# A change to a kernel

A Trainium2 kernel in raw Bass. Each change is traced through the code before it is run; then its result is given, and at the end why.

## The inputs

From the reference program:

~~~python
kernel_name = 'mk_vit_tower_d1_tok_img4096_r4_139fcb'
~~~

The reference program's inputs, by name, type and shape:

~~~text
x: float32 [16, 128, 64, 2]
L0_tok_log_dt: float32 [128]
L0_tok_B: float32 [128, 64, 2]
L0_tok_inv_A_real: float32 [128, 64]
L0_tok_A_imag: float32 [128, 64]
L0_attn_wq: float32 [1024, 1024]
L0_attn_wk: float32 [1024, 1024]
L0_attn_wv: float32 [1024, 1024]
L0_attn_wo: float32 [1024, 1024]
L0_ffn_qweight_t: int8 [1024, 1024]
L0_ffn_wscale: float32 [1024]
L0_ffn_bias: float32 [1024]
~~~

## The kernel

This version passes the check below. Parts that the changes do not touch are left out, as marked.

~~~python
from contextlib import ExitStack
import concourse.bass as bass
from concourse import mybir
F32 = mybir.dt.float32
F16 = mybir.dt.float16
BF16 = mybir.dt.bfloat16
I32 = mybir.dt.int32
I8 = mybir.dt.int8
ALU = mybir.AluOpType
ACT = mybir.ActivationFunctionType
AX_X = mybir.AxisListType.X
P = 128
TWO_PI = 6.283185307179586
LOG2E = 1.4426950408889634
LN2_HI, LN2_LO = 0.693145751953125, 1.42860682030941723e-06
PI2_HI, PI2_MID, PI2_LO = 6.28125, 0.0019350051879882812, 3.0199159819567e-07
ROUND = 12582912.0
SIN_SCALE = 6.2831850
EPS = 1e-5
# ... lines 20 to 25 stand in the diff
    chain(dve.tensor_scalar(k, x, LOG2E, ROUND, ALU.mult, ALU.add))
    chain(dve.tensor_scalar(k, k, ROUND, -126.0, ALU.subtract, ALU.max))
    chain(dve.tensor_scalar(k, k, 127.0, None, ALU.min))
    chain(dve.scalar_tensor_tensor(out=r, in0=k, scalar=-LN2_HI, in1=x, op0=ALU.mult, op1=ALU.add))
    chain(dve.scalar_tensor_tensor(out=r, in0=k, scalar=-LN2_LO, in1=r, op0=ALU.mult, op1=ALU.add))
    chain(dve.tensor_scalar(r, r, -0.35, 0.35, ALU.max, ALU.min))
    chain(dve.tensor_scalar(p, r, 1.0 / 5040, None, ALU.mult))
    for c in (1.0 / 720, 1.0 / 120, 1.0 / 24, 1.0 / 6, 0.5, 1.0):
        chain(dve.scalar_tensor_tensor(out=p, in0=p, scalar=c, in1=r, op0=ALU.add, op1=ALU.mult))
    chain(dve.tensor_scalar(k, k, 127.0, 8388608.0, ALU.add, ALU.mult))
    chain(dve.tensor_copy(k_int, k))
    chain(dve.tensor_copy(two_k, k_int.bitcast(F32)))
def vit_block(nc, x, log_dt, B, inv_A_real, A_imag, wq, wk, wv, wo, w8, wscale, bias, consts, out):
    NB, H, N, _ = x.shape
    L = out.shape[2]
    NA = L // P
    HALF = L // 2
    HEADS, HD = 32, 32
    WAVES = HEADS // 4
    HC = 16
    NCH = H // HC
    assert (NB * NA, H, 2 * N, HEADS * HD) == (P, P, P, L)
    k_dram = nc.dram_tensor("k_dram", (NB * NA, H, P), F32, kind="Internal").ap()
    with ExitStack() as ctx:
        def sb(name, shape, dt=F32, c=ctx):
            return c.enter_context(nc.sbuf_tensor(name, shape, dt))
        def sem(name):
            return ctx.enter_context(nc.semaphore(name))
        cst = sb("cst", [P, C_COLS])
        ident = cst[:, C_IDENT:C_IDENT + P]
# ... lines 56 to 59 left out
        identb = sb("identb", [P, P], BF16)
        unscale = sb("unscale", [P, 4])
        consts_in = sem("consts_in")
        with ExitStack() as s1:
            def tb(name, shape, dt=F32):
                return s1.enter_context(nc.sbuf_tensor(name, shape, dt))
            params_in, x_in = sem("params_in"), sem("x_in")
            chain_s = sem("chain_s")
            small_act = sem("small_act")
            small_rdy = sem("small_rdy")
            dup_rdy = sem("dup_rdy")
            tr_full, tr_taken = sem("tr_full"), sem("tr_taken")
            expo_rdy, mag_rdy = sem("expo_rdy"), sem("mag_rdy")
            ang_rdy, sin_rdy, f2_rdy = sem("ang_rdy"), sem("sin_rdy"), sem("f2_rdy")
            f1a_rdy, f1b_rdy = sem("f1a_rdy"), sem("f1b_rdy")
            k_full, k_taken = sem("k_full"), sem("k_taken")
            k_stored = [sem("k_stored0"), sem("k_stored1")]
# ... lines 77 to 98 left out
            ps_t = s1.enter_context(nc.psum_tensor("ps_t", [P, 4, 4, P], F32))
            ps_k = s1.enter_context(nc.psum_tensor("ps_k", [P, 4, 4, P], F32))
# ... lines 101 to 114 left out
            block = s1.enter_context(nc.Block())
# ... lines 116 to 130 left out
            def _(dve):
# ... lines 132 to 141 left out
                chain(dve.tensor_copy(identb[:], ident))
# ... lines 143 to 153 left out
                chain(dve.tensor_scalar(s(7), s(7), ROUND, None, ALU.subtract))
                for part in (PI2_HI, PI2_MID, PI2_LO):
                    chain(dve.scalar_tensor_tensor(out=s(6), in0=s(7), scalar=-part, in1=s(6),
# ... lines 157 to 168 left out
                chain(dve.tensor_scalar(s(11), s(11), ROUND, None, ALU.subtract))
                chain(dve.tensor_tensor(s(12), frac, s(11), ALU.subtract))
# ... lines 171 to 173 left out
                chain(dve.tensor_scalar(s(15), s(15), ROUND, None, ALU.subtract))
                chain(dve.tensor_tensor(s(14), s(14), s(15), ALU.subtract))
# ... lines 176 to 180 left out
                chain(dve.tensor_scalar(k1[:], k1[:], ROUND, None, ALU.subtract))
                chain(dve.tensor_tensor(ang1[:], ang1[:], k1[:], ALU.subtract))
                dve.sem_inc(small_rdy, 1)
                dve.wait_ge(x_in, 16)
                for part in range(2):
                    for r in range(2):
                        dve.tensor_copy(xd[:, part, :, :, r], xn[:, :, :, part]).then_inc(dup_rdy, 1)
# ... lines 188 to 194 left out
                chain(dve.tensor_tensor(s(18), s(0), s(1), ALU.subtract))
# ... lines 196 to 204 left out
                chain(dve.tensor_tensor(s(0), s(1), s(0), ALU.subtract))
# ... lines 206 to 216 left out
                chain(dve.tensor_tensor(t1[:], t1[:], mg1[:], ALU.subtract))
# ... lines 218 to 226 left out
                def angles(q):
                    if q >= 2:
                        dve.wait_ge(f2_rdy, q - 1)
                    for h in range(HC):
                        last = dve.tensor_scalar(ang[:, q % 2, h], steps, frac_row[:, q * HC + h:q * HC + h + 1],
                                                 quarter, ALU.mult, ALU.add)
                    chain(last)
                    chain(dve.tensor_scalar(rnd[:], ang[:, q % 2], ROUND, ROUND, ALU.add, ALU.subtract))
                    dve.tensor_tensor(ang[:, q % 2], ang[:, q % 2], rnd[:], ALU.subtract).then_inc(ang_rdy, 1)
                angles(0)
                for q in range(NCH):
                    if q + 1 < NCH:
                        angles(q + 1)
                    hs = slice(q * HC, q * HC + HC)
# ... lines 241 to 249 left out
            def _(pool):
                pool.wait_ge(tr_taken, len(groups))
                for q in range(NCH):
                    hs = slice(q * HC, q * HC + HC)
# ... lines 254 to 262 left out
            def _(act):
                act.wait_ge(small_rdy, 2)
                act.activation(w1[:, 12], w1[:, 12], ACT.Sin, scale=SIN_SCALE).then_inc(small_act, 1)
                act.activation(w1[:, 13], w1[:, 13], ACT.Sin, scale=SIN_SCALE).then_inc(small_act, 1)
                act.activation(ang1[:], ang1[:], ACT.Sin, scale=SIN_SCALE).then_inc(small_act, 1)
                act.activation(mg1[:], mg1[:], ACT.Exp).then_inc(small_act, 1)
                for g, (a, b) in enumerate(groups):
                    act.wait_ge(tr_full, g + 1)
                    act.activation(rows[:, a:b], ps_t[:, g % 4, 0:b - a], ACT.Copy).then_inc(tr_taken, 1)
                def evacuate(q):
                    for g in range(q * HC // 4, (q + 1) * HC // 4):
# ... lines 274 to 276 left out
                        act.activation(kst[:, g % 2], ps_k[:, g % 4], ACT.Copy).then_inc(k_taken, 1)
                for q in range(NCH):
                    hs = slice(q * HC, q * HC + HC)
# ... lines 280 to 282 left out
                    act.activation(ang[:, q % 2], ang[:, q % 2], ACT.Sin, scale=SIN_SCALE).then_inc(sin_rdy, 1)
# ... lines 284 to 287 left out
            def _(pe):
                pe.wait_ge(consts_in, 16)
                for g, (a, b) in enumerate(groups):
# ... lines 291 to 300 left out
                    for t in range(a, b):
                        last = pe.transpose(ps_t[:, g % 4, t - a], source(t), ident)
                    last.then_inc(tr_full, 1)
                for q in range(NCH):
# ... lines 305 to 307 left out
                    for h in range(HC):
# ... lines 309 to 313 left out
                        last = pe.matmul(o, f1b[:, h].rearrange("p c a -> p (c a)"), mag[:, q * HC + h], start=False, stop=True)
                        if h % 4 == 3:
                            last.then_inc(k_full, 1)
        wh = sb("wh", [P, 4, NA, L], F16)
        wl = sb("wl", [P, 4, NA, L], F16)
        wf = sb("wf", [P, NA, L], BF16)
        with ExitStack() as s2:
            def tb(name, shape, dt=F32):
                return s2.enter_context(nc.sbuf_tensor(name, shape, dt))
# ... lines 323 to 329 left out
            ps_w = s2.enter_context(nc.psum_tensor("ps_w", [P, 8, 4, P], F32))
            w_in = [sem(f"w_in{r}") for r in range(RING)]
            w8_in = sem("w8_in")
            chain_w = sem("chain_w")
            max_rdy, all_rdy, scale_rdy = sem("max_rdy"), sem("all_rdy"), sem("scale_rdy")
            wt_full, wt_high, wt_taken = sem("wt_full"), sem("wt_high"), sem("wt_taken")
            w8_rdy = sem("w8_rdy")
# ... lines 337 to 341 left out
            block = s2.enter_context(nc.Block())
# ... lines 343 to 354 left out
            def _(dve):
# ... lines 356 to 360 left out
                def largest(m):
                    for j in range(NA):
                        arrived(dve, m, j)
                        last = dve.tensor_reduce(mx[:, m, j:j + 1], nat[:, slot(m, j)], AX_X, ALU.max,
                                                 apply_absolute_value=True)
                    chain(last)
# ... lines 367 to 376 left out
                def low(m):
                    for hf in range(2):
                        for k in range(NA):
                            g = 2 * NA * m + NA * hf + k
                            dve.wait_ge(wt_high, g + 1)
                            dve.scalar_tensor_tensor(out=wl[:, m, k, hf * HALF:(hf + 1) * HALF],
                                                     in0=ps_w[:, g % 8].rearrange("p j c -> p (j c)"), scalar=wscl[:, m:m + 1],
                                                     in1=wh[:, m, k, hf * HALF:(hf + 1) * HALF],
                                                     op0=ALU.mult, op1=ALU.subtract).then_inc(wt_taken, 1)
                for m in range(4):
                    largest(m)
                    power(m)
                    low(m)
# ... lines 390 to 396 left out
            def _(act):
                for m in range(4):
                    act.wait_ge(scale_rdy, m + 1)
                    for hf in range(2):
                        for k in range(NA):
                            g = 2 * NA * m + NA * hf + k
                            act.wait_ge(wt_full, g + 1)
                            act.activation(wh[:, m, k, hf * HALF:(hf + 1) * HALF], ps_w[:, g % 8].rearrange("p j c -> p (j c)"), ACT.Copy,
                                           scale=wscl[:, m:m + 1]).then_inc(wt_high, 1)
                    if m == 1:
                        act.wait_ge(w8_in, 16)
                        act.activation(wf[:].rearrange("p k n -> p (k n)"), w8s[:].rearrange("p k n -> p (k n)").bitcast(I8), ACT.Copy).then_inc(w8_rdy, 1)
                act.wait_ge(w8_rdy, 1)
            @block.tensor
            def _(pe):
                for m in range(4):
                    for hf in range(2):
                        for j in range(4):
                            arrived(pe, m, 4 * hf + j)
                        for k in range(NA):
                            g = 2 * NA * m + NA * hf + k
                            if g >= 8:
                                pe.wait_ge(wt_taken, g - 7)
                            for j in range(4):
                                last = pe.transpose(ps_w[:, g % 8, j], nat[:, slot(m, 4 * hf + j), k * P:(k + 1) * P], ident)
                            last.then_inc(wt_full, 1)
        kl = sb("kl", [P, L])
        hb = sb("hb", [P, L])
# ... lines 425 to 434 stand in the diff
        q8t = ot[:, 1].bitcast(BF16)
        wsc, bia = sb("wsc", [P, L]), sb("bia", [P, L])
        negmax = sb("negmax", [P, 2, 4])
        rden = sb("rden", [P, 2, 4])
        coef = sb("coef", [P, 5])
        st = sb("st", [P, 2, 24])
        sti = sb("sti", [P, 2], I32)
        quant = sb("quant", [P, 3])
# ... lines 443 to 449 stand in the diff
        masked, den_rdy = sem("masked"), sem("den_rdy")
# ... lines 451 to 460 stand in the diff
        x2_rdy, hbias_rdy, q8_rdy = sem("x2_rdy"), sem("hbias_rdy"), sem("q8_rdy")
        q8_full, q8_taken = sem("q8_full"), sem("q8_taken")
        f_full, f_taken, out_rdy = sem("f_full"), sem("f_taken"), sem("out_rdy")
        def need(eng, s, value):
            if not isinstance(value, int) or value > 0:
                eng.wait_ge(s, value)
        def head(w, j):
            return 16 * (w // 4) + 4 * j + w % 4
        def hs_(t, hf):
            return t[:, hf * HALF:(hf + 1) * HALF]
        k_rows = k_dram.rearrange("(c a) h s -> c h a s", a=NA)
        def batch_of(ap, b):
            return ap[b] if isinstance(b, int) else ap[bass.ds(b, 1)].rearrange("o h a s -> (o h) a s")
        def out_of(b):
            return out[b] if isinstance(b, int) else out[bass.ds(b, 1)].rearrange("o h l -> (o h) l")
        block = ctx.enter_context(nc.Block())
        @block.sync
        def _(sp):
            sp.dma_start(wsc[:], wscale.rearrange("(o n) -> o n", o=1).to_broadcast([P, L])).then_inc(rows_in, 16)
            sp.dma_start(bia[:], bias.rearrange("(o n) -> o n", o=1).to_broadcast([P, L])).then_inc(rows_in, 16)
            def load_kernel(b):
                need(sp, x_full, 2 * b)
                sp.dma_start(kl[:].rearrange("p (a s) -> p a s", s=P), batch_of(k_rows, b)).then_inc(kl_in, 16)
            def load_residual(b):
                need(sp, stored, 16 * b)
# ... lines 486 to 491 left out
            def iteration(i, prev=True, after=True):
                if after:
                    load_kernel(i + 2)
                if prev:
                    store(i - 1)
                load_residual(i)
            iteration(0, prev=False)
            with sp.Fori(1, NB - 2) as i:
                iteration(i)
            iteration(NB - 2, after=False)
            iteration(NB - 1, after=False)
# ... lines 503 to 514 left out
        def _(dve):
            N1, N2 = 14, 17
            class Links:
                def __init__(self, s, base):
                    self.s, self.at = s, base
                def __call__(self, ins):
                    ins.then_inc(self.s, 1)
                    self.at = self.at + 1
                    dve.wait_ge(self.s, self.at)
# ... lines 524 to 532 left out
            def statistics(link, which, src):
                for hf in range(2):
                    last = dve.bn_stats(st[:, which, 6 * hf:6 * hf + 6], hs_(src, hf))
                link(last)
# ... lines 537 to 542 left out
            def norm1(b):
                dve.wait_ge(kl_in, 16 * (b + 1))
                link = Links(dch1, b * N1)
                r = statistics(link, 0, kl)
                dve.tensor_scalar(kl[:], kl[:], st[:, 0, 12:13], r, ALU.subtract, ALU.mult).then_inc(x_rdy, 1)
            def norm2a(b):
                link = Links(dch, b * N2)
                dve.wait_ge(op_taken, 2 * b + 2)
                statistics(link, 1, hb)
            def norm2b(b):
                link = Links(dch, b * N2 + 14)
                r = columns(1)[7]
                dve.tensor_scalar(tmp[:], hb[:], st[:, 1, 12:13], r, ALU.subtract, ALU.mult).then_inc(x2_rdy, 1)
                dve.wait_ge(x2_rdy, b + 1)
                link(dve.tensor_reduce(quant[:, 0:1], tmp[:], AX_X, ALU.max, apply_absolute_value=True))
                link(dve.tensor_scalar(quant[:, 1:2], quant[:, 0:1], 1.0 / 127.0, None, ALU.mult))
                dve.tensor_scalar(quant[:, 2:3], quant[:, 1:2], 1e-12, None, ALU.max).then_inc(quant_c, 1)
                dve.wait_ge(quant_c, b + 1)
                dve.reciprocal(quant[:, 2:3], quant[:, 2:3]).then_inc(quant_r, 1)
            def quantise(b):
                link = Links(dch, b * N2 + 16)
# ... lines 564 to 574 stand in the diff
                dve.scalar_tensor_tensor(out=d3[:, :, 0], in0=s3[:, :, 0], scalar=c, in1=t3[:, :, 1],
                                         op0=ALU.mult, op1=ALU.subtract)
                dve.scalar_tensor_tensor(out=d3[:, :, 1], in0=s3[:, :, 1], scalar=c, in1=t3[:, :, 0],
                                         op0=ALU.mult, op1=ALU.add).then_inc(done, 1)
            def mask_and_max(i, w):
                dve.wait_ge(s_full, WAVES * i + w + 1)
                s4 = sc[:, w % 2]
                dve.tensor_tensor(s4, s4, mask.unsqueeze(1).to_broadcast([P, 4, P]), ALU.add).then_inc(masked, 1)
                dve.wait_ge(masked, WAVES * i + w + 1)
# ... lines 584 to 597 stand in the diff
                                         op0=ALU.mult, op1=ALU.mult).then_inc(f_taken, 1)
                dve.wait_ge(f_taken, 2 * b + hf + 1)
                if hf == 0:
                    dve.wait_ge(hbias_rdy, b + 1)
                last = dve.tensor_tensor(hs_(hb, hf), hs_(hb, hf), hs_(tmp, hf), ALU.add)
                if hf == 1:
                    last.then_inc(out_rdy, 1)
            def residual(b, hf):
                if hf == 0:
                    dve.wait_ge(h_in, 16 * (b + 1))
                dve.wait_ge(op_full, 2 * b + hf + 1)
                dve.scalar_tensor_tensor(out=hs_(hb, hf), in0=pj[:, hf], scalar=coef[:, 4:5], in1=hs_(hb, hf),
                                         op0=ALU.mult, op1=ALU.add).then_inc(op_taken, 1)
            dve.wait_ge(rows_in, 32)
            for m, sc_ in ((0, HD ** -0.5 / X_SCALE), (1, 1.0 / X_SCALE)):
                for r, t in enumerate((cosine, sine)):
                    dve.tensor_scalar(coef[:, 2 * m + r:2 * m + r + 1], t, unscale[:, m:m + 1], sc_,
# ... lines 615 to 674 stand in the diff
            with dve.Fori(1, NB - 2) as i:
                iteration(i)
            iteration(NB - 2, after=False)
            iteration(NB - 1, nxt=False, after=False)
            norm2a(NB - 1)
            norm2b(NB - 1)
            quantise(NB - 1)
            ffn_out(NB - 1, 0)
# ... lines 683 to 691 stand in the diff
                if q:
                    need(act, q8_rdy, b - 1)
# ... lines 694 to 827 stand in the diff
                        turn(i, step - 1)
# ... lines 829 to 895 stand in the diff
    import numpy as _np
    import concourse.bacc as _bacc
    from concourse import mybir as _mybir
    from concourse.bass_utils import run_bass_kernel_spmd as _run
    nc = _bacc.Bacc("TRN2", target_bir_lowering=False, num_devices=1)
    arrays, args = {}, []
    for name in _INS:
        a = _np.ascontiguousarray(inputs[name])
        if a.dtype == _np.int8:
            a = a.view(_np.int32)
        arrays[f"in_{name}"] = a
        args.append(nc.dram_tensor(f"in_{name}", a.shape, _mybir.dt.from_np(a.dtype), kind="ExternalInput").ap())
    cst = _np.zeros((128, C_COLS), _np.float32)
    cst[:, C_IDENT:C_IDENT + 128] = _np.eye(128)
    cst[:, C_MASK:C_MASK + 128] = _np.triu(_np.full((128, 128), MASKED), 1)
# ... lines 911 to 920 left out
~~~

## The check

Each version is built for the chip and then run in the instruction-level simulator with its race detector on. The run must end, and the outputs must be finite and agree with the reference within bounds. A version can fail by a data race, a semaphore race, a deadlock, NaN or inf, wrong values, a read of memory that it has not written, or a refusal by the build. The simulator fills memory that was never written with NaN and refuses most reads of bytes that still belong to an earlier tile.

## Change 1, to the kernel above

~~~diff
--- before.py
+++ after.py
@@ -20,6 +20,7 @@
 MASKED = -1e30
 X_SCALE = 256.0
 W_TOP = 16384.0
+P_SCALE = 16384.0
 V_SHIFT = 2.0 ** -11
 C_IDENT, C_MASK, C_STEP, C_COS, C_SIN, C_QUARTER, C_COLS = 0, 128, 256, 384, 385, 386, 392
 def exp_steps(dve, chain, x, k, r, p, two_k, k_int):
@@ -425,10 +426,11 @@
         tmp = sb("tmp", [P, L])
         xth, xtl = sb("xth", [P, NA, P], F16), sb("xtl", [P, NA, P], F16)
         qr, kr = sb("qr", [P, L]), sb("kr", [P, L])
-        qt, kt = sb("qt", [P, NA, P]), sb("kt", [P, NA, P])
-        v = sb("v", [P, HEADS, HD + 1])
+        qt, kt = sb("qt", [P, 2, NA, P], F16), sb("kt", [P, 2, NA, P], F16)
+        vh = sb("vh", [P, HEADS, HD + 1], F16)
+        vl = sb("vl", [P, HEADS, HD], F16)
         pr = sb("pr", [P, 2, 4, P])
-        pt = sb("pt", [P, 2, 4, P])
+        pt = sb("pt", [P, 2, 2, 4, P], F16)
         o = sb("o", [P, HEADS, HD])
         ot = sb("ot", [P, 2, NA, P], F16)
         q8 = ot[:, 0].bitcast(BF16)
@@ -443,7 +445,7 @@
         pj = ctx.enter_context(nc.psum_tensor("pj", [P, 2, HALF], F32))
         sc = ctx.enter_context(nc.psum_tensor("sc", [P, 2, 4, P], F32))
         ptp = ctx.enter_context(nc.psum_tensor("ptp", [P, 2, 4, P], F32))
-        ops = ctx.enter_context(nc.psum_tensor("ops", [P, 2, HALF], F32))
+        ops = ctx.enter_context(nc.psum_tensor("ops", [P, 2, 4, P], F32))
         rows_in, ready3, coef_rdy = sem("rows_in"), sem("ready3"), sem("coef_rdy")
         kl_in, h_in, stored = sem("kl_in"), sem("h_in"), sem("stored")
         dch, dch1, quant_c, quant_r = sem("dch"), sem("dch1"), sem("quant_c"), sem("quant_r")
@@ -451,10 +453,11 @@
         x_rdy, x_full, x_high, x_low = sem("x_rdy"), sem("x_full"), sem("x_high"), sem("x_low")
         q_full, q_sin, q_rot = sem("q_full"), sem("q_sin"), sem("q_rot")
         k_full3, k_sin, k_rot = sem("k_full3"), sem("k_sin"), sem("k_rot")
-        v_full, v_taken = sem("v_full"), sem("v_taken")
-        qt_full, qt_taken, kt_full, kt_taken = sem("qt_full"), sem("qt_taken"), sem("kt_full"), sem("kt_taken")
+        v_full, v_high, v_low = sem("v_full"), sem("v_high"), sem("v_low")
+        qt_full, qt_high, qt_low = sem("qt_full"), sem("qt_high"), sem("qt_low")
+        kt_full, kt_high, kt_low = sem("kt_full"), sem("kt_high"), sem("kt_low")
         s_full, max_taken, p_rdy = sem("s_full"), sem("max_taken"), sem("p_rdy")
-        pt_full, pt_taken = sem("pt_full"), sem("pt_taken")
+        pt_full, pt_high, pt_low = sem("pt_full"), sem("pt_high"), sem("pt_low")
         pv_full, o_normed = sem("pv_full"), sem("o_normed")
         o_full, o_high, o_low = sem("o_full"), sem("o_high"), sem("o_low")
         op_full, op_taken = sem("op_full"), sem("op_taken")
@@ -564,11 +567,20 @@
                 dve.wait_ge(quant_r, b + 1)
                 link(dve.tensor_scalar(tmp[:], tmp[:], quant[:, 2:3], ROUND, ALU.mult, ALU.add))
                 dve.tensor_scalar(q8.rearrange("p k t -> p (k t)"), tmp[:], ROUND, None, ALU.subtract).then_inc(q8_rdy, 1)
-            def low_part(b, hf, full_high, psum_scale, high, low, done):
-                dve.wait_ge(full_high, 2 * b + hf + 1)
+            def low_part(b, hf, bank, high_done, psum_scale, high, low, done):
+                dve.wait_ge(high_done, 2 * b + hf + 1)
                 ks = slice(4 * hf, 4 * hf + 4)
-                dve.scalar_tensor_tensor(out=low[:, ks], in0=pj[:, hf].rearrange("p (k t) -> p k t", t=P), scalar=psum_scale,
+                dve.scalar_tensor_tensor(out=low[:, ks], in0=bank[:, hf], scalar=psum_scale,
                                          in1=high[:, ks], op0=ALU.mult, op1=ALU.subtract).then_inc(done, 1)
+            def values_low(b, hf):
+                dve.wait_ge(v_high, 2 * b + hf + 1)
+                hh = slice(16 * hf, 16 * hf + 16)
+                dve.scalar_tensor_tensor(out=vl[:, hh], in0=pj[:, hf].rearrange("p (j d) -> p j d", d=HD), scalar=V_SHIFT / X_SCALE,
+                                         in1=vh[:, hh, 0:HD], op0=ALU.mult, op1=ALU.subtract).then_inc(v_low, 1)
+            def probabilities_low(i, w):
+                dve.wait_ge(pt_high, WAVES * i + w + 1)
+                dve.scalar_tensor_tensor(out=pt[:, w % 2, 1], in0=ptp[:, w % 2], scalar=P_SCALE, in1=pt[:, w % 2, 0],
+                                         op0=ALU.mult, op1=ALU.subtract).then_inc(pt_low, 1)
             def rotate(b, hf, sin_done, c, dst, done):
                 dve.wait_ge(sin_done, 2 * b + hf + 1)
                 s3, t3, d3 = (a.rearrange("p (m r) -> p m r", r=2) for a in (pj[:, hf], hs_(tmp, hf), hs_(dst, hf)))
@@ -584,14 +596,11 @@
                 dve.tensor_reduce(negmax[:, w % 2], s4, AX_X, ALU.max, negate=True).then_inc(max_taken, 1)
             def normalise(i, w):
                 dve.wait_ge(pv_full, WAVES * i + w + 1)
-                res = ops[:, w % 2, 0:4 * (HD + 1)].rearrange("p (j d) -> p j d", d=HD + 1)
+                res = ops[:, w % 2].rearrange("p k t -> p (k t)")[:, 0:4 * (HD + 1)].rearrange("p (j d) -> p j d", d=HD + 1)
                 dve.reciprocal(rden[:, w % 2], res[:, :, HD]).then_inc(den_rdy, 1)
                 dve.wait_ge(den_rdy, WAVES * i + w + 1)
                 dve.tensor_tensor(o[:, head(w, 0):head(w, 3) + 1:4], res[:, :, 0:HD],
                                   rden[:, w % 2].unsqueeze(2).to_broadcast([P, 4, HD]), ALU.mult).then_inc(o_normed, 1)
-            def keys_transposed(i, hf):
-                dve.wait_ge(kt_full, 2 * i + hf + 1)
-                dve.tensor_copy(kt[:, 4 * hf:4 * hf + 4], pj[:, hf].rearrange("p (k t) -> p k t", t=P)).then_inc(kt_taken, 1)
             def ffn_out(b, hf):
                 dve.wait_ge(f_full, 2 * b + hf + 1)
                 dve.scalar_tensor_tensor(out=hs_(tmp, hf), in0=pj[:, hf], scalar=quant[:, 1:2], in1=hs_(wsc, hf),
@@ -615,60 +624,62 @@
                                       ALU.mult, ALU.mult).then_inc(coef_rdy, 1)
             dve.tensor_scalar(coef[:, 4:5], unscale[:, 2:3], unscale[:, 3:4], 1.0 / V_SHIFT,
                               ALU.mult, ALU.mult).then_inc(coef_rdy, 1)
-            dve.memset(v[:, :, HD:HD + 1], 1.0).then_inc(coef_rdy, 1)
+            dve.memset(vh[:, :, HD:HD + 1], 1.0).then_inc(coef_rdy, 1)
             dve.wait_ge(coef_rdy, 6)
+            queries = (q_sin, coef[:, 0:1], qr, q_rot)
+            keys = (k_sin, coef[:, 2:3], kr, k_rot)
+            x_parts = (ptp, x_high, X_SCALE, xth, xtl, x_low)
+            qt_parts = (sc, qt_high, 1.0, qt[:, 0], qt[:, 1], qt_low)
+            kt_parts = (sc, kt_high, 1.0, kt[:, 0], kt[:, 1], kt_low)
+            o_parts = (ops, o_high, 1.0, ot[:, 0], ot[:, 1], o_low)
             norm1(0)
             for hf in range(2):
-                low_part(0, hf, x_high, X_SCALE, xth, xtl, x_low)
+                low_part(0, hf, *x_parts)
             norm1(1)
-            for hf in range(2):
-                rotate(0, hf, q_sin, coef[:, 0:1], qr, q_rot)
-            for hf in range(2):
-                rotate(0, hf, k_sin, coef[:, 2:3], kr, k_rot)
-            for hf in range(2):
-                low_part(1, hf, x_high, X_SCALE, xth, xtl, x_low)
+            for rotated in (queries, keys):
+                for hf in range(2):
+                    rotate(0, hf, *rotated)
+            for hf in range(2):
+                values_low(0, hf)
+            for b, parts in ((0, qt_parts), (0, kt_parts), (1, x_parts)):
+                for hf in range(2):
+                    low_part(b, hf, *parts)
             def iteration(i, prev=True, nxt=True, after=True):
-                keys_transposed(i, 0)
-                keys_transposed(i, 1)
-                mask_and_max(i, 0)
-                if prev:
-                    norm2a(i - 1)
-                mask_and_max(i, 1)
-                if prev:
-                    norm2b(i - 1)
-                mask_and_max(i, 2)
-                normalise(i, 0)
-                if prev:
-                    quantise(i - 1)
-                mask_and_max(i, 3)
-                normalise(i, 1)
-                if nxt:
-                    rotate(i + 1, 0, q_sin, coef[:, 0:1], qr, q_rot)
-                mask_and_max(i, 4)
-                normalise(i, 2)
-                mask_and_max(i, 5)
-                normalise(i, 3)
-                if nxt:
-                    rotate(i + 1, 1, q_sin, coef[:, 0:1], qr, q_rot)
-                mask_and_max(i, 6)
-                normalise(i, 4)
-                mask_and_max(i, 7)
-                normalise(i, 5)
-                if nxt:
-                    rotate(i + 1, 0, k_sin, coef[:, 2:3], kr, k_rot)
-                    rotate(i + 1, 1, k_sin, coef[:, 2:3], kr, k_rot)
-                normalise(i, 6)
-                normalise(i, 7)
+                for step in range(WAVES + 2):
+                    if step < WAVES:
+                        mask_and_max(i, step)
+                    if 1 <= step <= WAVES:
+                        probabilities_low(i, step - 1)
+                    if step >= 2:
+                        normalise(i, step - 2)
+                    if prev:
+                        if step == 0:
+                            norm2a(i - 1)
+                        if step == 1:
+                            norm2b(i - 1)
+                        if step == 2:
+                            quantise(i - 1)
+                    if nxt:
+                        if step in (2, 3):
+                            rotate(i + 1, step - 2, *queries)
+                        if step in (5, 6):
+                            rotate(i + 1, step - 5, *keys)
+                        if step in (8, 9):
+                            values_low(i + 1, step - 8)
+                    if after and step == 7:
+                        norm1(i + 2)
                 if prev:
                     ffn_out(i - 1, 0)
                     ffn_out(i - 1, 1)
-                if after:
-                    norm1(i + 2)
                 for hf in range(2):
-                    low_part(i, hf, o_high, 1.0, ot[:, 0], ot[:, 1], o_low)
+                    low_part(i, hf, *o_parts)
                 if after:
                     for hf in range(2):
-                        low_part(i + 2, hf, x_high, X_SCALE, xth, xtl, x_low)
+                        low_part(i + 2, hf, *x_parts)
+                if nxt:
+                    for parts in (qt_parts, kt_parts):
+                        for hf in range(2):
+                            low_part(i + 1, hf, *parts)
                 residual(i, 0)
                 residual(i, 1)
             iteration(0, prev=False)
@@ -683,9 +694,9 @@
             ffn_out(NB - 1, 1)
         @block.scalar
         def _(act):
-            def high_part(b, hf, full, scale, high, done):
+            def high_part(b, hf, bank, full, scale, high, done):
                 act.wait_ge(full, 2 * b + hf + 1)
-                act.activation(high[:, 4 * hf:4 * hf + 4], pj[:, hf].rearrange("p (k t) -> p k t", t=P), ACT.Copy,
+                act.activation(high[:, 4 * hf:4 * hf + 4], bank[:, hf], ACT.Copy,
                                scale=scale).then_inc(done, 1)
             def sine_part(b, hf, full, c, done, q):
                 act.wait_ge(full, 2 * b + hf + 1)
@@ -694,134 +705,176 @@
                 else:
                     act.wait_ge(q_rot, 2 * b + hf + 1)
                 act.activation(hs_(tmp, hf), pj[:, hf], ACT.Copy, scale=c).then_inc(done, 1)
-            def values(b, hf):
+            def values_high(b, hf):
                 act.wait_ge(v_full, 2 * b + hf + 1)
-                act.activation(v[:, 16 * hf:16 * hf + 16, 0:HD], pj[:, hf].rearrange("p (j d) -> p j d", d=HD), ACT.Copy,
-                               scale=V_SHIFT / X_SCALE).then_inc(v_taken, 1)
+                act.activation(vh[:, 16 * hf:16 * hf + 16, 0:HD], pj[:, hf].rearrange("p (j d) -> p j d", d=HD), ACT.Copy,
+                               scale=V_SHIFT / X_SCALE).then_inc(v_high, 1)
             def probabilities(i, w):
                 act.wait_ge(max_taken, WAVES * i + w + 1)
                 need(act, pt_full, WAVES * i + w - 1)
                 for j in range(4):
                     last = act.activation(pr[:, w % 2, j], sc[:, w % 2, j], ACT.Exp, bias=negmax[:, w % 2, j:j + 1])
                 last.then_inc(p_rdy, 1)
-            def probabilities_back(i, w):
+            def probabilities_high(i, w):
                 act.wait_ge(pt_full, WAVES * i + w + 1)
                 need(act, pv_full, WAVES * i + w - 1)
-                act.activation(pt[:, w % 2], ptp[:, w % 2], ACT.Copy).then_inc(pt_taken, 1)
+                act.activation(pt[:, w % 2, 0], ptp[:, w % 2], ACT.Copy, scale=P_SCALE).then_inc(pt_high, 1)
+            def quantised_back(b, hf):
+                act.wait_ge(q8_full, 2 * b + hf + 1)
+                act.activation(q8t[:, 4 * hf:4 * hf + 4], sc[:, hf].rearrange("p j c -> p (j c)").bitcast(BF16)[:, 0:HALF].rearrange("p (k t) -> p k t", t=P),
+                               ACT.Copy).then_inc(q8_taken, 1)
+            x_parts = (ptp, x_full, X_SCALE, xth, x_high)
+            qt_parts = (sc, qt_full, 1.0, qt[:, 0], qt_high)
+            kt_parts = (sc, kt_full, 1.0, kt[:, 0], kt_high)
+            o_parts = (ops, o_full, 1.0, ot[:, 0], o_high)
             act.wait_ge(coef_rdy, 6)
             for hf in range(2):
-                high_part(0, hf, x_full, X_SCALE, xth, x_high)
+                high_part(0, hf, *x_parts)
             for hf in range(2):
                 sine_part(0, hf, q_full, coef[:, 1:2], q_sin, True)
             for hf in range(2):
                 sine_part(0, hf, k_full3, coef[:, 3:4], k_sin, False)
             for hf in range(2):
-                values(0, hf)
-            for hf in range(2):
-                high_part(1, hf, x_full, X_SCALE, xth, x_high)
+                values_high(0, hf)
+            for b, parts in ((0, qt_parts), (0, kt_parts), (1, x_parts)):
+                for hf in range(2):
+                    high_part(b, hf, *parts)
             def iteration(i, prev=True, nxt=True, after=True):
+                for step in range(WAVES + 1):
+                    if step < WAVES:
+                        probabilities(i, step)
+                    if step >= 1:
+                        probabilities_high(i, step - 1)
+                    if nxt and step in (2, 3):
+                        sine_part(i + 1, step - 2, q_full, coef[:, 1:2], q_sin, True)
+                    if nxt and step in (5, 6):
+                        sine_part(i + 1, step - 5, k_full3, coef[:, 3:4], k_sin, False)
+                if nxt:
+                    values_high(i + 1, 0)
+                if prev:
+                    quantised_back(i - 1, 0)
+                    quantised_back(i - 1, 1)
+                if nxt:
+                    values_high(i + 1, 1)
                 for hf in range(2):
-                    act.wait_ge(qt_full, 2 * i + hf + 1)
-                    act.activation(qt[:, 4 * hf:4 * hf + 4], pj[:, hf].rearrange("p (k t) -> p k t", t=P), ACT.Copy).then_inc(qt_taken, 1)
-                for w in range(WAVES + 1):
-                    if w < WAVES:
-                        probabilities(i, w)
-                    if w >= 1:
-                        probabilities_back(i, w - 1)
-                    if nxt and w in (3, 5):
-                        sine_part(i + 1, (w - 3) // 2, q_full, coef[:, 1:2], q_sin, True)
-                    if nxt and w in (7, 8):
-                        sine_part(i + 1, w - 7, k_full3, coef[:, 3:4], k_sin, False)
-                if prev:
-                    for hf in range(2):
-                        act.wait_ge(q8_full, 2 * (i - 1) + hf + 1)
-                        act.activation(q8t[:, 4 * hf:4 * hf + 4], pj[:, hf].bitcast(BF16)[:, 0:HALF].rearrange("p (k t) -> p k t", t=P), ACT.Copy).then_inc(q8_taken, 1)
-                if nxt:
-                    for hf in range(2):
-                        values(i + 1, hf)
-                for hf in range(2):
-                    high_part(i, hf, o_full, 1.0, ot[:, 0], o_high)
+                    high_part(i, hf, *o_parts)
                 if after:
                     for hf in range(2):
-                        high_part(i + 2, hf, x_full, X_SCALE, xth, x_high)
+                        high_part(i + 2, hf, *x_parts)
+                if nxt:
+                    for parts in (qt_parts, kt_parts):
+                        for hf in range(2):
+                            high_part(i + 1, hf, *parts)
             iteration(0, prev=False)
             with act.Fori(1, NB - 2) as i:
                 iteration(i)
             iteration(NB - 2, after=False)
             iteration(NB - 1, nxt=False, after=False)
             for hf in range(2):
-                act.wait_ge(q8_full, 2 * (NB - 1) + hf + 1)
-                act.activation(q8t[:, 4 * hf:4 * hf + 4], pj[:, hf].bitcast(BF16)[:, 0:HALF].rearrange("p (k t) -> p k t", t=P), ACT.Copy).then_inc(q8_taken, 1)
+                quantised_back(NB - 1, hf)
         @block.tensor
         def _(pe):
-            def transposes(src, hf, full, idt=ident, view=None):
-                dst = pj[:, hf] if view is None else pj[:, hf].bitcast(view)[:, 0:HALF]
+            def transposes(src, hf, bank, full):
                 for k in range(4):
-                    last = pe.transpose(dst[:, k * P:(k + 1) * P], src[:, 4 * hf + k], idt)
+                    last = pe.transpose(bank[:, hf, k], src[:, 4 * hf + k], ident)
                 last.then_inc(full, 1)
-            def products(m, hf, high, low, full, part):
+            def products(m, hf, high, low, full, parts=range(3)):
                 hx = slice(hf * HALF, (hf + 1) * HALF)
                 todo = [(k, a, w) for k in range(NA) for a, w in ((high, wh), (high, wl), (low, wh))]
                 for n, (k, a, w) in enumerate(todo):
-                    if n // (len(todo) // 2) == part:
+                    if n // NA in parts:
                         last = pe.matmul(pj[:, hf], a[:, k], w[:, m, k, hx], start=n == 0, stop=n == len(todo) - 1)
-                if part == 1:
+                if 2 in parts:
                     last.then_inc(full, 1)
             def scores(i, w):
-                if w % 4 == 0:
-                    pe.wait_ge(qt_taken, 2 * i + w // 4 + 1)
-                    pe.wait_ge(kt_taken, 2 * i + w // 4 + 1)
+                if w < 2:
+                    pe.wait_ge(kt_low, 2 * i + w + 1)
                 need(pe, p_rdy, WAVES * i + w - 1)
                 g = slice(HD * (w % 4), HD * (w % 4) + HD)
                 for c in range(4):
                     chunk = 4 * (w // 4) + c
-                    last = pe.matmul(sc[:, w % 2, c], qt[g, chunk], kt[g, chunk], start=True, stop=True)
+                    for n, (qp, kp) in enumerate(((0, 0), (0, 1), (1, 0))):
+                        last = pe.matmul(sc[:, w % 2, c], qt[g, qp, chunk], kt[g, kp, chunk], start=n == 0, stop=n == 2)
                 last.then_inc(s_full, 1)
             def turn(i, w):
                 pe.wait_ge(p_rdy, WAVES * i + w + 1)
-                need(pe, pt_taken, WAVES * i + w - 1)
+                need(pe, pt_low, WAVES * i + w - 1)
                 for j in range(4):
                     last = pe.transpose(ptp[:, w % 2, j], pr[:, w % 2, j], ident)
                 last.then_inc(pt_full, 1)
             def weigh(i, w):
-                pe.wait_ge(pt_taken, WAVES * i + w + 1)
+                pe.wait_ge(pt_low, WAVES * i + w + 1)
                 need(pe, o_normed, WAVES * i + w - 1)
                 for j in range(4):
-                    last = pe.matmul(ops[:, w % 2, j * (HD + 1):(j + 1) * (HD + 1)], pt[:, w % 2, j], v[:, head(w, j)],
-                                     start=True, stop=True)
+                    at, h = j * (HD + 1), head(w, j)
+                    pe.matmul(oview[:, w % 2, at:at + HD + 1], pt[:, w % 2, 0, j], vh[:, h], start=True, stop=False)
+                    pe.matmul(oview[:, w % 2, at:at + HD], pt[:, w % 2, 0, j], vl[:, h], start=False, stop=False)
+                    last = pe.matmul(oview[:, w % 2, at:at + HD + 1], pt[:, w % 2, 1, j], vh[:, h], start=False, stop=True)
                 last.then_inc(pv_full, 1)
             def ffn(b, hf):
                 pe.wait_ge(q8_taken, 2 * b + 2)
                 for k in range(NA):
                     last = pe.matmul(pj[:, hf], q8t[:, k], wf[:, k, hf * HALF:(hf + 1) * HALF], start=k == 0, stop=k == NA - 1)
                 last.then_inc(f_full, 1)
-            kl3, q3, k3, q83 = (t.rearrange("p (k t) -> p k t", t=P) for t in (kl[:], qr[:], kr[:], q8.rearrange("p k t -> p (k t)")))
+            def quantised(b):
+                pe.wait_ge(q8_rdy, b + 1)
+                for hf in range(2):
+                    dst = sc[:, hf].rearrange("p j c -> p (j c)").bitcast(BF16)
+                    for k in range(4):
+                        last = pe.transpose(dst[:, k * P:(k + 1) * P], q8[:, 4 * hf + k], identb[:])
+                    last.then_inc(q8_full, 1)
+            kl3, q3, k3 = (t[:].rearrange("p (k t) -> p k t", t=P) for t in (kl, qr, kr))
             o3 = o[:].rearrange("p (k j) d -> p k (j d)", j=4)
+            oview = ops[:].rearrange("p b k t -> p b (k t)")
             pe.wait_ge(x_rdy, 1)
             for hf in range(2):
-                transposes(kl3, hf, x_full)
+                transposes(kl3, hf, ptp, x_full)
             pe.wait_ge(x_low, 2)
-            for m, full, taken in ((0, q_full, x_low), (1, k_full3, q_rot), (2, v_full, k_rot)):
+            for m, full, taken in ((0, q_full, None), (1, k_full3, q_rot), (2, v_full, k_rot)):
                 for hf in range(2):
-                    pe.wait_ge(taken, hf + 1)
-                    products(m, hf, xth, xtl, full, 0)
-                    products(m, hf, xth, xtl, full, 1)
+                    if taken is not None:
+                        pe.wait_ge(taken, hf + 1)
+                    products(m, hf, xth, xtl, full)
+            for hf in range(2):
+                transposes(q3, hf, sc, qt_full)
+            for hf in range(2):
+                pe.wait_ge(qt_low, hf + 1)
+                transposes(k3, hf, sc, kt_full)
             pe.wait_ge(x_rdy, 2)
             for hf in range(2):
-                pe.wait_ge(v_taken, hf + 1)
-                transposes(kl3, hf, x_full)
+                transposes(kl3, hf, ptp, x_full)
             def iteration(i, prev=True, nxt=True, after=True):
-                for hf in range(2):
-                    if prev:
-                        pe.wait_ge(op_taken, 2 * (i - 1) + hf + 1)
-                    else:
-                        pe.wait_ge(x_low, 2 + hf + 1)
-                    pe.wait_ge(q_rot, 2 * i + hf + 1)
-                    transposes(q3, hf, qt_full)
-                for hf in range(2):
-                    pe.wait_ge(qt_taken, 2 * i + hf + 1)
-                    pe.wait_ge(k_rot, 2 * i + hf + 1)
-                    transposes(k3, hf, kt_full)
+                def projections(step):
+                    if step == 0:
+                        pe.wait_ge(x_low, 2 * (i + 1) + 2)
+                        if prev:
+                            pe.wait_ge(op_taken, 2 * (i - 1) + 1)
+                        else:
+                            pe.wait_ge(v_low, 1)
+                        products(0, 0, xth, xtl, q_full, (0, 1))
+                    if step == 1:
+                        products(0, 0, xth, xtl, q_full, (2,))
+                        if prev:
+                            pe.wait_ge(op_taken, 2 * (i - 1) + 2)
+                        else:
+                            pe.wait_ge(v_low, 2)
+                        products(0, 1, xth, xtl, q_full, (0,))
+                    if step == 2:
+                        products(0, 1, xth, xtl, q_full, (1, 2))
+                    if step == 3:
+                        pe.wait_ge(q_rot, 2 * (i + 1) + 1)
+                        products(1, 0, xth, xtl, k_full3, (0, 1))
+                    if step == 4:
+                        products(1, 0, xth, xtl, k_full3, (2,))
+                        pe.wait_ge(q_rot, 2 * (i + 1) + 2)
+                        products(1, 1, xth, xtl, k_full3, (0,))
+                    if step == 5:
+                        products(1, 1, xth, xtl, k_full3, (1, 2))
+                    if step == 6:
+                        pe.wait_ge(k_rot, 2 * (i + 1) + 1)
+                        products(2, 0, xth, xtl, v_full, (0,))
+                    if step == 7:
+                        products(2, 0, xth, xtl, v_full, (1,))
                 for step in range(WAVES):
                     scores(i, step)
                     if step >= 1:
@@ -829,67 +882,53 @@
                     if step >= 2:
                         weigh(i, step - 2)
                     if nxt:
-                        hf, part = step % 4 // 2, step % 2
-                        if step < 4:
-                            if part == 0:
-                                pe.wait_ge(x_low, 2 * (i + 1) + 2)
-                                pe.wait_ge(kt_taken, 2 * i + hf + 1)
-                            products(0, hf, xth, xtl, q_full, part)
-                        else:
-                            if part == 0:
-                                pe.wait_ge(q_rot, 2 * (i + 1) + hf + 1)
-                            products(1, hf, xth, xtl, k_full3, part)
+                        projections(step)
                 turn(i, WAVES - 1)
                 weigh(i, WAVES - 2)
+                if nxt:
+                    products(2, 0, xth, xtl, v_full, (2,))
                 if prev:
-                    pe.wait_ge(q8_rdy, i)
+                    quantised(i - 1)
+                weigh(i, WAVES - 1)
+                if nxt:
+                    pe.wait_ge(k_rot, 2 * (i + 1) + 2)
+                    products(2, 1, xth, xtl, v_full)
+                if prev:
                     for hf in range(2):
                         if nxt:
-                            pe.wait_ge(k_rot, 2 * (i + 1) + hf + 1)
+                            pe.wait_ge(v_low, 2 * (i + 1) + hf + 1)
                         else:
-                            pe.wait_ge(kt_taken, 2 * i + hf + 1)
-                        transposes(q83, hf, q8_full, identb[:], BF16)
-                weigh(i, WAVES - 1)
-                if prev:
-                    ffn(i - 1, 0)
-                    ffn(i - 1, 1)
-                if nxt:
-                    for hf in range(2):
-                        if prev:
-                            pe.wait_ge(f_taken, 2 * (i - 1) + hf + 1)
-                        else:
-                            pe.wait_ge(k_rot, 2 * (i + 1) + hf + 1)
-                        products(2, hf, xth, xtl, v_full, 0)
-                        products(2, hf, xth, xtl, v_full, 1)
+                            pe.wait_ge(op_taken, 2 * (i - 1) + hf + 1)
+                        ffn(i - 1, hf)
+                pe.wait_ge(o_normed, WAVES * i + WAVES)
                 for hf in range(2):
-                    pe.wait_ge(o_normed, WAVES * i + 4 * hf + 4)
-                    if nxt:
-                        pe.wait_ge(v_taken, 2 * (i + 1) + hf + 1)
-                    else:
-                        pe.wait_ge(f_taken, 2 * (i - 1) + hf + 1)
-                    transposes(o3, hf, o_full)
+                    transposes(o3, hf, ops, o_full)
                 if after:
                     pe.wait_ge(x_rdy, i + 3)
                     for hf in range(2):
-                        pe.wait_ge(o_low, 2 * i + hf + 1)
-                        transposes(kl3, hf, x_full)
+                        transposes(kl3, hf, ptp, x_full)
+                if nxt:
+                    for hf in range(2):
+                        transposes(q3, hf, sc, qt_full)
                 for hf in range(2):
                     pe.wait_ge(o_low, 2 * i + 2)
-                    if after:
-                        pe.wait_ge(x_low, 2 * (i + 2) + hf + 1)
-                    products(3, hf, ot[:, 0], ot[:, 1], op_full, 0)
-                    products(3, hf, ot[:, 0], ot[:, 1], op_full, 1)
+                    if prev:
+                        pe.wait_ge(f_taken, 2 * (i - 1) + hf + 1)
+                    else:
+                        pe.wait_ge(v_low, 2 * (i + 1) + hf + 1)
+                    products(3, hf, ot[:, 0], ot[:, 1], op_full)
+                    if nxt:
+                        pe.wait_ge(qt_low, 2 * (i + 1) + hf + 1)
+                        transposes(k3, hf, sc, kt_full)
             iteration(0, prev=False)
             with pe.Fori(1, NB - 2) as i:
                 iteration(i)
             iteration(NB - 2, after=False)
             iteration(NB - 1, nxt=False, after=False)
-            pe.wait_ge(q8_rdy, NB)
+            quantised(NB - 1)
             for hf in range(2):
                 pe.wait_ge(op_taken, 2 * (NB - 1) + hf + 1)
-                transposes(q83, hf, q8_full, identb[:], BF16)
-            ffn(NB - 1, 0)
-            ffn(NB - 1, 1)
+                ffn(NB - 1, hf)
 _INS = ["x", "L0_tok_log_dt", "L0_tok_B", "L0_tok_inv_A_real", "L0_tok_A_imag", "L0_attn_wq", "L0_attn_wk",
         "L0_attn_wv", "L0_attn_wo", "L0_ffn_qweight_t", "L0_ffn_wscale", "L0_ffn_bias"]
 def kernel(**inputs):
~~~

### Trace

1. The hunks in order.
- Constants: adds `P_SCALE = 16384`.
- Buffers: `qt`, `kt` become F16 `[P,2,NA,P]`. `v` becomes `vh` and `vl`. `pt` becomes F16 `[P,2,2,4,P]`.
- PSUM: `ops` becomes `[P,2,4,P]`.
- Semaphores: `_taken` ones become `_high`/`_low` pairs for v, qt, kt, pt.
- DVE helpers: `low_part` takes a bank; adds `values_low`, `probabilities_low`; drops `keys_transposed`.
- DVE prelude and iteration are reordered; `norm1(i + 2)` moves to step 7.
- ACT: `high_part` takes a bank; adds `quantised_back`.
- PE: x transposes go to `ptp`, q/k/q8 transposes to `sc`, o transposes to `ops`; `products` splits in thirds.

2. Space. With L=1024, NA=8, HALF=512: qt and kt stay at 4096 B each, pt stays 4096 B, and 4224 B of v becomes 2112+2048=4160 B. SBUF shrinks by 64 B. `pj`, `sc`, `ptp`, `ops` take two 2 KiB banks each, eight in all, as before. Four semaphores are added, against the 256 on the core, of which some are reserved.

3. Operand legality. `scalar_tensor_tensor` in `low_part`, `values_low`, `probabilities_low` takes one PSUM input and one SBUF input; the Trainium skill allows at most one from PSUM. F16 outputs go to SBUF. Matmul operands are F16 on both sides. The BF16 transposes fill an unbroken run of 512 two-byte slots from a bank start, so the pairing rule places each element properly.

4. Do the accumulation groups in `weigh` damage each other? For each j: 33 columns with `start=True`, 32 columns accumulated, 33 columns with `stop=True`. The next j's start clears the bits of the whole bank, but group j is already finished and its data remains. `scores` also finishes three products per chunk before the next. The halves of `products` interleave only with work in other banks; 24 entries with `n // NA` give parts 0, 1, 2, each issued once per bank. These groups close.

5. Bank `sc`. At the end of iteration i, `turn(i,7)` waits `p_rdy >= 8i+8`, so both score banks are read out. `quantised(i-1)` writes them next; `ffn` waits `q8_taken >= 2(i-1)+2` before the q3 transposes reuse them. k3 waits `qt_low >= 2(i+1)+hf+1`, and DVE's low part itself waits for ACT's high part, so both readers are done. `scores(i,0)` waits `kt_low >= 2i+1`, `scores(i,1)` waits `2i+2`. At i=0 the prelude supplies the counts; at NB-1 there is no next q/k, and the final `quantised(NB-1)` follows `ffn(NB-2)`'s wait.

6. Bank `ptp`. x transposes for batch i+2 follow `weigh(i,7)`, which waited `pt_low >= 8i+8`. The danger is `turn(i+1,0)`, whose own `pt_low` wait knows nothing of x. It is issued in step 1, after `projections(0)` at step 0 waited `x_low >= 2(i+2)+2`. In NB-1 no projections run, but iteration NB-2 wrote no x into `ptp`.

7. Bank `ops`. o transposes wait `o_normed >= 8i+8`; `weigh(i+1,0)` comes after PE's `o_low >= 2i+2`. Both banks are then free.

8. Bank `pj`. Bank 0 goes q, k (`q_rot`), v (`k_rot`), ffn (`v_low`), wo (`f_taken`), next q (`op_taken`). Bank 1 has the same chain. For i=0, `v_low` replaces the absent waits: 1 and 2 for the first q, 3 and 4 for wo. For NB-1, ffn waits `op_taken`.

9. Can ACT overwrite `vh` while `weigh(i,7)` reads it? `products(2, 0, ..., (2,))` raises `v_full` before `weigh(i, WAVES - 1)` is issued, so `values_high(i+1,0)` may run at the same time. It writes heads 0 to 15. `head(7,j)` is 16+4j+3, that is 19, 23, 27, 31; waves 4 to 7 read only heads 16 to 31, and waves 0 to 3 were issued before that `v_full`. The Trainium skill states matmuls complete in program order. `values_low` touches the same heads of `vl`. Half 1 is produced after `weigh(i,7)`. Disjoint bytes close this.

10. Are `vh` and `vl` complete when read? At i=0, steps 0 and 1 wait `v_low` 1 and 2, before `weigh(0,0)` at step 2. Later batches were waited for before ffn or wo in the preceding iteration. The ones column has its memset under `coef_rdy` 6.

11. `tmp` and `ot`. `sine_part(i+1,...)` waits `q8_rdy >= i`, which follows `quantise(i-1)` on DVE step 2, before the rotate there. For batch 1 that wait vanishes, but ACT's `values_high(0,1)` needed `v_full` 2, which needed `k_rot` 2, so tmp's last reads are over. `q8` and `q8t` share `ot`: `o_full` follows both ffn halves on PE, and `quantise(i-1)` follows `op_taken >= 2i`.

12. Cycles. Step 2: PE scores(2) needs `p_rdy` of wave 0; DVE masks wave 2; ACT runs probabilities(2), then high(1); DVE low(1), normalise(0), quantise, then rotate after ACT's sine, whose q product ended at PE step 1. PE step 3 needs `q_rot` half 0 from DVE step 2; step 4 needs half 1 from step 3; step 6 needs `k_rot` half 0 from step 5, fed by PE step 4. Tail: v half 0, q8 transposes, weigh 7, then v half 1 after `k_rot` from DVE step 6. ACT follows values 0, q8, values 1; DVE follows the same v halves, then ffn_out. Then o, x, qt, kt appear in one order on ACT and DVE, and PE issues wo half 0 and k half 0, wo half 1 and k half 1 without needing `residual`. No cycle.

13. Does moved `norm1(i+2)` stall? `load_kernel(i+2)` needs `x_full >= 2(i+2)`, reached when batch i+1 was transposed at the end of iteration i-1; SP issues it before `store(i-1)`. At i=0, `x_full` 4 comes from the prelude.

14. Numbers. A probability of 1 becomes 16384, inside F16. The same factor enters the ones column through high and low parts, so the quotient cancels it. Only low-times-low terms are dropped.

15. Left-out lines cover Pool, stores and statistics, whose semaphore names stay unchanged. No fault was found. The riskiest new access is `values_high(i+1,0)` beside `weigh(i,7)`, closed by `return 16 * (w // 4) + 4 * j + w % 4`. The forecast is a pass.

Verdict before the run: it passes the check (chance of passing: 84 in 100).

### Result

The version passed the check.

## Why change 1 passed

A near version failed with a data race:

~~~text
PsumBankConflict: PSUM bank conflict (core 0): Activation READ(sc) and the earlier PE WRITE(sc) both use PSUM bank 3, partitions 0-31, and nothing orders them: the earlier instruction is PE instruction #7808 and engine Activation is only synchronized with PE instructions through #7786.
Prior Instruction I-5346 :  PE Matmult out=[dt.float32@sc_set+896:[[1024, 128], [1, 128]]] in=[dt.float16@kt_set+65920:[[2048, 32], [1, 128]], dt.float16@qt_set+65920:[[2048, 32], [1, 128]]] start_tensor_calc=True stop_tensor_calc=False tile_size=(32, 128) tile_position=(32, 0) 
[cut]
~~~

From that version to this one:

~~~diff
--- before.py
+++ after.py
@@ -788,7 +788,6 @@
                     last.then_inc(full, 1)
             def scores(i, w):
-                if w % 4 == 0:
-                    pe.wait_ge(qt_low, 2 * i + w // 4 + 1)
-                    pe.wait_ge(kt_low, 2 * i + w // 4 + 1)
+                if w < 2:
+                    pe.wait_ge(kt_low, 2 * i + w + 1)
                 need(pe, p_rdy, WAVES * i + w - 1)
                 g = slice(HD * (w % 4), HD * (w % 4) + HD)
~~~

The easiest place to break is bank 1 of `sc`, which holds half 1 of the transposed keys until ACT and DVE have both read it, and then takes wave 1's scores. `pe.wait_ge(kt_low, 2 * i + w + 1)` under `if w < 2:` keeps it right: wave 1 waits for 2i+2, and DVE's low part runs only after ACT's high part.

The near version asked for `kt_low` only at `w % 4 == 0`: 2i+1 at wave 0 and 2i+2 at wave 4. In most iterations another wait covered wave 1: `projections(0)` waits `op_taken`, whose residual DVE issues after the key low parts, or, at i=0, `x_low` 4, which DVE raises after them. Iteration NB-1 has `nxt=False`, so no projections run and wave 1 is uncovered.

The message fits: the PE write at `sc` offset 896 = 512 + 3·128 is bank 1, chunk 3, and `tile_position=(32, 0)` means w % 4 = 1. The ACT read is likely the key `high_part` of half 1; the message does not name its wave. The rule comes from the message and a skill page: the Trainium skill's PSUM page forbids two engines in one bank and quadrant at once. That the chip runs this version cleanly is not run.

The trace in hindsight. The forecast was right. Step 5 decided it: it gives `kt_low` 2i+1 for wave 0 and 2i+2 for wave 1, which is the wait the near version lacked, though it does not say that only iteration NB-1 depends on it. Step 3 is too wide in one clause: `ffn` multiplies `q8t` by `wf`, both BF16, not F16, which leaves its conclusion standing. Recounted: 64 B saved, four semaphores added, heads 19, 23, 27 and 31 in wave 7, `x_full` 4 from the prelude. Step 15 ranked `values_high` beside `weigh(i,7)` as the riskiest access; its head count holds, but the near run shows the `sc` handover as the place that broke. The pass settles, for the simulator, the doubts about cycles and shared buffers. Step 15 left the Pool, store and statistics lines unexamined.

To carry over. When transposes move into a double-banked PSUM tensor that later waves reuse, check that the first write to each bank waits for that bank's own last reader, and check it in the final iteration, where the skipped work takes its waits with it.
